# A change to a kernel

A Trainium2 kernel in raw Bass. Each change is traced through the code before it is run; then its result is given, and at the end why.

## The inputs

From the reference program:

~~~python
kernel_name = 'mk_recurrent_d1_jaxref_r4_57ef6a'
~~~

The reference program's inputs, by name, type and shape:

~~~text
L0_attn_x: float32 [4, 1024, 256]
L0_attn_Wq: float32 [256, 1024]
L0_attn_bq: float32 [1024]
L0_attn_Wkv: float32 [256, 256]
L0_attn_bkv: float32 [256]
L0_attn_Wo: float32 [1024, 256]
L0_ffn_router_w: float32 [256, 8]
L0_ffn_router_b: float32 [8]
L0_ffn_w1: float32 [8, 256, 1024]
L0_ffn_b1: float32 [8, 1024]
L0_ffn_w2: float32 [8, 1024, 256]
L0_ffn_b2: float32 [8, 256]
~~~

## The kernel

This version passes the check below. Parts that the changes do not touch are left out, as marked.

~~~python
from contextlib import ExitStack
import numpy as np
import concourse.bass as bass
from concourse import mybir
F32, F16, BF16, I32, U32 = (mybir.dt.float32, mybir.dt.float16, mybir.dt.bfloat16, mybir.dt.int32,
                            mybir.dt.uint32)
ALU, ACT, AX = mybir.AluOpType, mybir.ActivationFunctionType, mybir.AxisListType
ds = bass.ds
P = 128
WS = 64.0
EPS = 1e-5
MASKED = -3.0e38
FAR = -3.0e38
HEADS, HD = 8, 128
BLK = 256
PASSES = ((0, 0), (0, 1), (1, 0))
# ... lines 17 to 41 left out
        self.nc, self.at = nc, -(-at // 64) * 64
# ... lines 43 to 50 left out
def build(nc, x, wq, bq, wkv, bkv, wo, rw, rb, w1, b1, w2, b2, cst, pe, out):
    NB_, T, D = x.shape
    N = NB_ * T
    NT = N // P
    E, _, H = w1.shape
    DC, HT = D // P, H // P
    QT = T // P
    MOST = N // BLK
    TWIN = N // P - 1
    UNITS = 2 * N // P + E - 1
    NBLK = UNITS - TWIN
    C_TH, C_BL = C_E + E, C_E + E + 2 * MOST
    C_FU = C_BL + UNITS
    C_LN, C_TK = C_FU + NBLK, C_FU + NBLK + P
# ... lines 65 to 70 left out
    WE = 2 * W1 + 2 * W2
    B_Q, B_K = E * HT, E * HT + HEADS
    PIECES = 8
# ... lines 74 to 76 left out
    of = out.rearrange("b t d -> (b t) d").rearrange("(n p) d -> p n d", p=P)
    xp_d = nc.dram_tensor("xn_split", (N, 2 * D), F16, kind="Internal").ap()
    xp_v = xp_d.rearrange("(n p) d -> p n d", p=P)
    rows_d = nc.dram_tensor("expert_rows", (SLOTS, 2 * D), F16, kind="Internal").ap()
    y_d = nc.dram_tensor("expert_outputs", (SLOTS, D), F32, kind="Internal").ap()
    y_v = y_d.rearrange("(k p) d -> p k d", p=P)
    xT_d = nc.dram_tensor("xn_turned", (NB_ - 1, P, QT * 2 * DC * P), F16, kind="Internal").ap()
    wo_d = nc.dram_tensor("wo_split", (P, 2, HEADS, D), F16, kind="Internal").ap()
    def tensors(ctx):
        def pb(name, shape, dt):
            return ctx.enter_context(nc.psum_tensor(name, shape, dt))
        def sem(name):
            return ctx.enter_context(nc.semaphore(name))
        return pb, sem
# ... lines 91 to 94 left out
    blk_e = kept.take("blk_e", [P, NBLK], I32)
    bias = kept.take("bias", [P, E * HT + HEADS + 2], F32)
    id16 = kept.take("id16", [P, P], F16)
# ... lines 98 to 100 left out
    wkv_p = kept.take("wkv_p", [P, 2, DC, 2 * HD], F16)
# ... lines 102 to 104 left out
    rowx = [moe.take(f"rowx{i}", [P, 2 * D], F16) for i in range(4)]
    bxT = [moe.take(f"bxT{i}", [P, 2, 2 * DC, P], F16) for i in range(3)]
    table_at = moe.at - 2 * 2 * 2 * DC * P * 2
    w_at = moe.at
    w_p = moe.take("w_p", [P, E * WE], F16)
    y = [moe.take(f"y{i}", [P, 2, D], F32) for i in range(3)]
    wo_b = moe.take("wo_b", [P, 2, 2, D], F16)
# ... lines 112 to 119 left out
    half = Arena(nc, x_at + NT * D * 2)
    w_raw.append(half.take("a_w_raw1", [P, PIECES, 512], F32))
    assert half.at <= raw_end
    xTb_next = top.take("xTb_next", [P, QT, 2 * DC, P], F16)
    wq_late = top.take("wq_late", [P, 2 * DC * HEADS * HD], F16)
    whole = ExitStack()
    wl = [whole.enter_context(nc.semaphore(f"w_loaded{i}")) for i in range(2)]
    ws_, wh_, wd_ = (whole.enter_context(nc.semaphore(s)) for s in ("w_scaled", "w_high", "w_done"))
# ... lines 128 to 133 left out
    y_o = [whole.enter_context(nc.semaphore(f"y_stored{i}")) for i in range(3)]
    xk_ = whole.enter_context(nc.semaphore("xT_kept"))
    wk_ = whole.enter_context(nc.semaphore("wo_kept"))
    ld = [whole.enter_context(nc.semaphore(f"rows_in{i}")) for i in range(3)]
    eu_ = whole.enter_context(nc.semaphore("e_up"))
    AHEAD = 8
# ... lines 140 to 151 left out
    PLAIN = TWIN - (NBLK - TWIN)
    ORDER = list(range(PLAIN)) + [b for j in range(NBLK - TWIN) for b in (PLAIN + j, TWIN + j)]
# ... lines 154 to 156 left out
    FLOW = [m for n in range(NBLK) for m in units_of(n)]
    def places_of(n):
        at = sum(len(units_of(k)) for k in range(n))
        return range(at, at + len(units_of(n)))
    def loaded(n):
        return sum(16 * len(units_of(k)) for k in range(2, n + 1) if k % 3 == n % 3)
    def load(eng, n):
        if n >= 3:
            eng.wait_ge(eu_, 4 * (n - 3) + 4)
        for t, m in enumerate(places_of(n)):
# ... lines 167 to 186 left out
    def halves(p):
# ... lines 188 to 199 left out
        at = e * WE + 2 * W1 + (part - 4) * 4 * D
        both = w_p[:, at:at + 4 * D].rearrange("p (g b d) -> p b g d", b=2, d=D)
        return both[:, 0], both[:, 1], D
    def split(eng, p):
# ... lines 204 to 210 left out
        eng.tensor_scalar(full, full, WS, 1.0, ALU.mult, ALU.mult).then_inc(ws_, 1)
# ... lines 212 to 218 left out
    def first_low(eng, q):
        hi, lo, _ = halves(q)
        eng.wait_ge(wh0_, q + 1)
        eng.scalar_tensor_tensor(lo, raw_of(q), WS, hi, ALU.mult, ALU.subtract).then_inc(wd_, 1)
    def put_wo(eng, i):
        eng.dma_start(wo_d[:, :, 2 * i:2 * i + 2, :], wo_b[:, :, :, :]).then_inc(wk_, 16)
    with whole:
        front(nc, locals())
        attention(nc, locals())
GROUPS = ((7,), (6, 0), (5, 1), (4, 2), (3,))
BUF = (0, 1, 0, 1, 2)
BACK = (3, 3, 2, 2, 5)
PAIRS = (3, 0, 2, 1)
# ... lines 232 to 239 stand in the diff
        for k in range(5 * heads):
            n, i = k // 5, k % 5
            b = n // HEADS
            job, bank = None, "J"
            if n == 0:
                job, bank = (("V", 0, 0), ("V", 0, 1), ("Q", 2, 0), ("Q", 2, 1), None)[i], ("J", "O0", "O1", "J", "")[i]
            elif i in (0, 2) and n + 2 < heads:
# ... lines 247 to 253 left out
    def issued(self, k):
        return sum(1 for s in self.at if s < k)
    def turned(self, q):
        return sum(1 for p in range(q + 1) if self.order[p][0] != "V")
# ... lines 258 to 261 left out
def routing(v, ctx, sem, psU):
    T, QT, D, DC, E, NT, NBLK, UNITS, MOST, TWIN = (v[k] for k in ("T", "QT", "D", "DC", "E", "NT", "NBLK", "UNITS", "MOST", "TWIN"))
    SC, HT, PIECES, CW, C_TH, C_BL, C_FU, C_LN, C_TK, C_TRI, TRI = (v[k] for k in ("SC", "HT", "PIECES", "CW", "C_TH", "C_BL", "C_FU", "C_LN", "C_TK", "C_TRI", "TRI"))
    pos, who, gate, blk_e, bias, id16, idb, maskb, pe_sb = (v[k] for k in (
        "pos", "who", "gate", "blk_e", "bias", "id16", "idb", "maskb", "pe_sb"))
# ... lines 267 to 275 left out
    def sb(name, shape, dt):
        return area.take("a_" + name, shape, dt)
    c_sb = sb("tables", [P, CW], F32)
    x_all = v["x_all"]
    xp = sb("xp", [P, NT, 2, D], F16)
    xT = sb("xT", [P, NT - QT, 2 * DC, P], F16)
    dead = Arena(v["nc"], v["x_at"])
    oh_r = dead.take("a_oh_r", [P, CHUNKS, P, PER], F16)
    assert dead.at <= v["x_at"] + NT * D * 2
    oh_q = sb("oh_q", [P, CHUNKS, UNITS, PER], F16)
    L, L2, slot = (sb(s, [P, NT, E], F32) for s in ("L", "L2", "slot"))
    both, oh = (sb(s, [P, 2, NT, E], F32) for s in ("both", "oh"))
    cand, oh0, oh1 = both[:, 0], oh[:, 0], oh[:, 1]
    tri16 = sb("tri16", [P, PARTS, TRI], F16)
    tot16 = sb("tot16", [P, PARTS * P], F16)
    over = Arena(v["nc"], v["table_at"])
    lane16 = over.take("a_lane16", [P, P, PER], F16)
    unit16 = over.take("a_unit16", [P, UNITS, PER], F16)
    assert over.at <= v["w_at"]
    ids16 = sb("ids16", [P, NT], F16)
    r16 = sb("r16", [P, COLS], F16)
    q16 = sb("q16", [P, COLS], F16)
    up16 = sb("up16", [P, P], F16)
    one16 = sb("one16", [P, P], F16)
# ... lines 300 to 303 left out
    rw_p = sb("rw_p", [P, 2, DC, E], F16)
# ... lines 305 to 307 left out
    M16 = sb("M16", [P, NT * E], F16)
    m_ = [sb(f"m{i}", [P, NT], F32) for i in range(2)]
    at_ = sb("at", [P, 2, NT], F32)
# ... lines 311 to 315 left out
    cmpb = sb("cmpb", [P, max(NBLK, 2 * MOST) * E], F32)
    bf = sb("bf", [P, 2, NBLK], F32)
# ... lines 318 to 325 left out
    s_x = [sem(f"x_loaded{i}") for i in range(LOADS)]
    s_w = [sem(f"w_in{i}") for i in range(4)]
    (s_c, s_ct, s_br, s_pe, s_z, s_one, s_bn, s_var, s_sd, s_rs, s_xn, s_xh, s_ld, s_t, s_ea, s_ed, s_cc, s_tab) = map(sem, (
        "tables_in", "prefix_table_in", "biases_in", "positions_in", "zeroed", "ones", "stats", "variance", "std", "rstd",
        "xn", "xn_hi", "xn_lo", "turned", "out_by_act", "out_by_dve", "casts", "tables_cast"))
    (s_b, s_bz, s_rh, s_rl, s_lg, s_ch, s_pos, s_diff, s_pick, s_tot, s_t16, s_cnt, s_e, s_oh, s_sp) = map(sem, (
        "bias_turned", "bias_kept", "rw_hi", "rw_lo", "logits", "chain", "slots_known",
        "top_diff", "picked", "totals", "totals_kept", "counted", "exp_diff", "one_hot", "slots_placed"))
    def before(p, some):
        return sum(1 for i in range(p + 1) if i in some)
    def turned(p):
        return xTb_next[:, 2 * p:2 * p + 2] if p < QT // 2 else xT[:, 2 * p - QT:2 * p - QT + 2]
# ... lines 338 to 344 left out
    def on_tensor(eng):
        def turn(p):
# ... lines 347 to 349 left out
            bank = turn_bank[p % 4].bitcast(F16)
            for t in range(2):
                for h in range(2):
                    for c in range(DC):
                        at = (4 * t + 2 * h + c) * P
                        mm = eng.transpose(bank[:, at:at + P], xp[:, 2 * p + t, h, c * P:(c + 1) * P], id16[:, :])
            mm.then_inc(s_t, 1)
        def logits(p):
# ... lines 358 to 360 left out
            for i in range(2):
                t, k = 2 * p + i, 0
                for a, b in PASSES:
                    for c in range(DC):
                        mm = eng.matmul(psL[:, t * E:(t + 1) * E], turned(p)[:, i, 2 * a + c, :], rw_p[:, b, c, :],
                                        start=(k == 0), stop=(k == 3 * DC - 1))
                        k += 1
            if p == TWOS - 1:
                mm.then_inc(s_lg, 1)
        def counts():
            eng.wait_ge(s_one, 1)
            eng.wait_ge(s_pick, 1)
            for h in range(PARTS):
                mm = eng.matmul(psJ[:, h * P:(h + 1) * P], M16[:, h * P:(h + 1) * P], one16[:, :], start=True, stop=True)
            mm.then_inc(s_tot, 1)
# ... lines 376 to 380 left out
        def place(s):
            eng.wait_ge(s_oh, s + 1)
            for j in range(PER):
                mm = eng.matmul(psJ[:, 0:UNITS], oh_r[:, s, :, j], oh_q[:, s, :, j],
                                start=(s == 0 and j == 0), stop=(s == CHUNKS - 1 and j == PER - 1))
            if s == CHUNKS - 1:
                mm.then_inc(s_sp, 1)
# ... lines 388 to 401 left out
    def on_scalar(eng):
        def high(p):
            eng.wait_ge(s_xn, p + 1)
            sl = slice(2 * p, 2 * p + 2)
            eng.activation(xp[:, sl, 0, :], x_all[:, sl, :], ACT.Copy).then_inc(s_xh, 1)
        def out(p):
            eng.wait_ge(s_t, p + 1)
            eng.activation(turned(p).rearrange("p t h n -> p (t h n)"), turn_bank[p % 4].bitcast(F16), ACT.Copy).then_inc(s_ea, 1)
# ... lines 410 to 413 left out
        for dst, src in ((rw_s[:, :, :], rw.rearrange("(c p) e -> p c e", p=P)),
# ... lines 415 to 418 left out
            eng.dma_start(dst, src).then_inc(s_br, 16)
# ... lines 420 to 423 left out
        for dst, src in ((id16[:, :], c_sb[:, 0:P]), (idb[:, :], c_sb[:, 0:P]), (maskb[:, :], c_sb[:, P:2 * P]),
                         (up16[:, :], c_sb[:, 2 * P:3 * P])):
            eng.activation(dst, src, ACT.Copy).then_inc(s_cc, 1)
        eng.wait_ge(s_br, 80)
        eng.activation(rw_p[:, 0], rw_s[:, :, :], ACT.Copy, scale=WS).then_inc(s_rh, 1)
        for k in range(2):
            sl = slice(k * HALF, (k + 1) * HALF)
            for p in range(k * TWOS // 2, (k + 1) * TWOS // 2):
                if p == k * TWOS // 2:
                    eng.wait_ge(s_var, k + 1)
                    eng.activation(rs[:, 0, sl], mv[:, sl, 1], ACT.Sqrt, bias=eps[:, :]).then_inc(s_sd, 1)
                high(p)
                if p >= 2 and p - 2 not in OUT_DVE:
                    out(p - 2)
                if p == 7:
                    eng.wait_ge(s_b, 1)
                    eng.activation(bias[:, 0:E * HT], psJ[:, 0:E * HT], ACT.Copy).then_inc(s_bz, 1)
                    eng.activation(bias[:, E * HT:ROWS - 1], psJ[:, E * HT:ROWS - 1], ACT.Copy, scale=SC).then_inc(s_bz, 1)
                    eng.activation(bias[:, ROWS - 1:], psJ[:, ROWS - 1:ROWS], ACT.Copy).then_inc(s_bz, 1)
# ... lines 443 to 446 left out
        for dst, src in ((tri16[:, :, :], c_sb[:, C_TRI:].rearrange("p (h t) -> p h t", t=TRI)),
                         (lane16[:, :, :], lanes.unsqueeze(2).to_broadcast([P, P, PER])),
                         (unit16[:, :, :], units.unsqueeze(2).to_broadcast([P, UNITS, PER])), (ids16[:, :], ids)):
            eng.activation(dst, src, ACT.Copy).then_inc(s_tab, 1)
# ... lines 451 to 458 left out
    def on_vector(eng):
# ... lines 460 to 470 left out
        def variance(n1, sl):
# ... lines 472 to 475 left out
            step(eng.tensor_scalar(mv[:, sl, 0], mv[:, sl, 0], 0.5, None, ALU.mult))
            link(eng.tensor_tensor(rs[:, 1, sl], rs[:, 1, sl], rs[:, 1, sl], ALU.mult))
            link(eng.tensor_scalar(rs[:, 1, sl], rs[:, 1, sl], 0.25, None, ALU.mult))
            eng.scalar_tensor_tensor(mv[:, sl, 1], rs[:, 2, sl], 1.0 / D, rs[:, 1, sl], ALU.mult, ALU.add).then_inc(s_var, 1)
        def rstd(k, sl):
# ... lines 481 to 483 left out
            link(eng.tensor_tensor(rs[:, 3, sl], rs[:, 2, sl], rs[:, 2, sl], ALU.mult))
            link(eng.tensor_tensor(rs[:, 3, sl], rs[:, 3, sl], rs[:, 1, sl], ALU.mult))
            link(eng.tensor_scalar(rs[:, 3, sl], rs[:, 3, sl], -0.5, 1.5, ALU.mult, ALU.add))
            eng.tensor_tensor(rs[:, 0, sl], rs[:, 2, sl], rs[:, 3, sl], ALU.mult).then_inc(s_rs, 1)
            eng.wait_ge(s_rs, k)
        def normal(p):
            for t in (2 * p, 2 * p + 1):
                a = eng.tensor_scalar(x_all[:, t, :], x_all[:, t, :], mv[:, t, 0:1], rs[:, 0, t:t + 1], ALU.subtract, ALU.mult)
# ... lines 492 to 496 left out
        def out(p):
            eng.wait_ge(s_t, p + 1)
            eng.tensor_copy(turned(p).rearrange("p t h n -> p (t h n)"), turn_bank[p % 4].bitcast(F16)).then_inc(s_ed, 1)
# ... lines 500 to 508 left out
        def choose(i):
            src, hot = ((L, oh0), (L2, oh1))[i]
            if i == 0:
                eng.wait_ge(s_lg, 1)
                link(eng.scalar_tensor_tensor(L[:, :, :], psL.rearrange("p (n e) -> p n e", e=E), 1.0 / WS,
                                              rbb[:, :].unsqueeze(1).to_broadcast([P, NT, E]), ALU.mult, ALU.add))
            link(eng.tensor_reduce(m_[i][:, :], src[:, :, :], AX.X, ALU.max))
            link(eng.tensor_tensor(cand[:, :, :], src[:, :, :], wide_e(m_[i][:, :]), ALU.is_lt))
            link(eng.scalar_tensor_tensor(cand[:, :, :], cand[:, :, :], float(E), numbers, ALU.mult, ALU.add))
            link(eng.tensor_reduce(ix[i][:, :], cand[:, :, :], AX.X, ALU.min))
            link(eng.tensor_tensor(hot[:, :, :], numbers, wide_e(ix[i][:, :]), ALU.is_equal))
            if i == 0:
                link(eng.scalar_tensor_tensor(L2[:, :, :], oh0[:, :, :], FAR, L[:, :, :], ALU.mult, ALU.add))
# ... lines 522 to 525 left out
        def gates():
# ... lines 527 to 529 left out
            step(eng.tensor_tensor(gate[:, 1, :], ex[:, 0, :], gate[:, 0, :], ALU.mult))
        def blocks():
# ... lines 532 to 542 left out
            step(eng.tensor_scalar(first[:, :], se[1][:, 1, E - 1:E], 2.0, 2.0 * TWIN, ALU.mult, ALU.max))
            step(eng.tensor_scalar(ends[:, :], se[1][:, 1, :], 2.0, None, ALU.mult))
            step(eng.tensor_scalar(lim[:, :], nbl[:, 1, :], float(BLK), None, ALU.mult))
            link(eng.tensor_tensor(se[0][:, :, :], se[1][:, :, :], nbl[:, :, :], ALU.subtract))
            link(eng.scalar_tensor_tensor(move[:, :], se[0][:, 0, :], first[:, :], ends[:, :], ALU.add, ALU.subtract))
        def ranks():
# ... lines 549 to 551 left out
            step(eng.scalar_tensor_tensor(slot[:, :, :], row(se[0][:, 1, :]), float(BLK), rank, ALU.mult, ALU.add))
            link(eng.tensor_tensor(cand[:, :, :], rank, row(lim[:, :]), ALU.is_ge))
            link(eng.tensor_tensor(cand[:, :, :], cand[:, :, :], row(move[:, :]), ALU.mult))
            link(eng.scalar_tensor_tensor(slot[:, :, :], cand[:, :, :], float(P), slot[:, :, :], ALU.mult, ALU.add))
        def slots():
            link(eng.tensor_tensor(both[:, :, :, :], oh[:, :, :, :], slot[:, :, :].unsqueeze(1).to_broadcast([P, 2, NT, E]), ALU.mult))
            link(eng.tensor_reduce(at_[:, :, :], both[:, :, :, :], AX.X, ALU.add))
# ... lines 559 to 561 left out
            eng.scalar_tensor_tensor(r16[:, :], q16[:, :], -float(P), at_[:, :, :].rearrange("p i n -> p (i n)"),
                                     ALU.mult, ALU.add).then_inc(s_pos, 1)
            eng.wait_ge(s_pos, 1)
        def owners():
            cb = cmpb[:, 0:NBLK * E].rearrange("p (k e) -> p k e", e=E)
            ones = NBLK - TWIN
            step(eng.tensor_scalar(last[:, :], se[1][:, 0, :], first[:, :], None, ALU.add))
            link(eng.tensor_tensor(cb, c_sb[:, C_FU:C_FU + NBLK].unsqueeze(2).to_broadcast([P, NBLK, E]),
                                   ends[:, :].unsqueeze(1).to_broadcast([P, NBLK, E]), ALU.is_ge))
            link(eng.tensor_reduce(bf[:, 0, :], cb, AX.X, ALU.add))
            link(eng.tensor_tensor(cb[:, 0:ones], c_sb[:, C_FU + TWIN:C_FU + NBLK].unsqueeze(2).to_broadcast([P, ones, E]),
                                   last[:, :].unsqueeze(1).to_broadcast([P, ones, E]), ALU.is_ge))
            step(eng.tensor_reduce(bf[:, 1, TWIN:], cb[:, 0:ones], AX.X, ALU.add))
            link(eng.scalar_tensor_tensor(bf[:, 0, :], bf[:, 0, :], float(E), bf[:, 0, :], ALU.is_lt, ALU.mult))
            link(eng.tensor_tensor(bf[:, 0, TWIN:], bf[:, 0, TWIN:], bf[:, 1, TWIN:], ALU.add))
            eng.tensor_scalar(blk_e[:, :], bf[:, 0, :], float(E - 1), None, ALU.min).then_inc(v["own_"], 1)
        def one_hots(s):
# ... lines 579 to 583 left out
            eng.tensor_tensor(oh_q[:, s], oh_q[:, s], ids16[:, c:c + PER].unsqueeze(1).to_broadcast([P, UNITS, PER]),
                              ALU.mult).then_inc(s_oh, 1)
# ... lines 586 to 593 left out
        for g in (5, 6, 7):
            stats(g)
            if g == 5:
                eng.wait_ge(s_rh, 1)
                eng.scalar_tensor_tensor(rw_p[:, 1], rw_s[:, :, :], WS, rw_p[:, 0], ALU.mult, ALU.subtract).then_inc(s_rl, 1)
# ... lines 599 to 632 left out
    def on_sync(eng):
# ... lines 634 to 639 left out
        for g in range(4):
            low_done(eng, 4 * g + 3)
            eng.dma_start(xp_v[:, g * QT:(g + 1) * QT, :], xp[:, g * QT:(g + 1) * QT].rearrange("p n h d -> p n (h d)")).then_inc(xs_, 16)
# ... lines 643 to 647 left out
        for b in range(3):
# ... lines 649 to 651 left out
            eng.dma_start(xT_d[b], xT[:, b * QT:(b + 1) * QT].rearrange("p t h n -> p (t h n)")).then_inc(v["xk_"], 16)
# ... lines 653 to 655 left out
def experts(v, ctx, sem, psU, psY):
    D, DC, E, HT, H, W1, W2, WE, NBLK, UNITS = (v[k] for k in ("D", "DC", "E", "HT", "H", "W1", "W2", "WE", "NBLK", "UNITS"))
    blk_e, bias, w_p, bxT, b2, y_v, ld, up_ = (v[k] for k in ("blk_e", "bias", "w_p", "bxT", "b2", "y_v", "ld", "eu_"))
# ... lines 659 to 661 left out
    wd_, PIECES, AHEAD, QT, y_o, y = (v[k] for k in ("wd_", "PIECES", "AHEAD", "QT", "y_o", "y"))
    R, U, PAIR = 2 * P, 6, HT // 2
    area = Arena(v["nc"], v["moe_at"])
    sb = area.take
    b2b = sb("b2b", [P, E * D], F32)
    h32 = [sb(f"h32_{i}", [P, 2, R], F32) for i in range(4)]
    hp = [sb(f"hp{i}", [P, 2, HT, R], F16) for i in range(2)]
    assert area.at <= v["top_at"]
    b_l = sem("b2_in")
    (rl_, hh_, hl_, dn_, yb_) = map(sem, ("e_relu", "e_hi", "e_lo", "e_down", "e_rows"))
# ... lines 672 to 692 left out
    def on_tensor(eng):
# ... lines 694 to 696 left out
        def up(n, g, k):
            w, tiles = PAIR * n + g // 2, len(units_of(n))
            a, b = PASSES[k // DC]
            c = k % DC
            mm = eng.matmul(psU[w % U][:, g % 2, 0:tiles * P].rearrange("p (t r) -> p t r", t=tiles),
                            weight(n, a * W1 + c * H + g * P, P), bxT[n % 3][:, 0:tiles, 2 * b + c, :],
                            start=(k == 0), stop=(k == 3 * DC - 1))
            if g % 2 and k == 3 * DC - 1:
                mm.then_inc(up_, 1)
        def down(n, t, g, k):
            a, b = PASSES[k]
            mm = eng.matmul(psY[n % 2][:, t, :], hp[n % 2][:, a, g, t * P:(t + 1) * P],
                            weight(n, 2 * W1 + (2 * g + b) * D, D),
                            start=(g == 0 and k == 0), stop=(g == HT - 1 and k == 2))
            if t == len(units_of(n)) - 1 and g == HT - 1 and k == 2:
                mm.then_inc(dn_, 1)
        def rooms(n, g):
            if n < NBLK and g % 2 == 0 and PAIR * n + g // 2 >= U:
# ... lines 715 to 719 left out
        for n in range(NBLK + 1):
            if n < NBLK:
# ... lines 722 to 731 left out
            even = n < NBLK and twin and len(units_of(n)) == 2
            for g in range(HT):
# ... lines 734 to 741 left out
                for k in range(3 * DC):
                    if 0 < n < NBLK and not even:
# ... lines 744 to 748 left out
                known = min(NBLK, n + 2 + max(0, n - 8))
                if g in (2, PAIR) and len(es) < known - (g == 2):
                    es.append(expert(eng, len(es)))
    def on_scalar(eng):
        def store(n):
            eng.wait_ge(yb_, n + 1)
            m, tiles = units_of(n)[0], len(units_of(n))
            eng.dma_start(y_v[:, m:m + tiles, :], y[n % 3][:, 0:tiles, :]).then_inc(y_o[n % 3], 16)
        eng.wait_ge(v["own_"], 1)
        for n in range(NBLK):
            e = expert(eng, n)
            rows = len(units_of(n)) * P
            for q in range(PAIR):
# ... lines 762 to 765 left out
                for g in range(2):
                    a = eng.activation(h32[w % 4][:, g, 0:rows], psU[w % U][:, g, 0:rows], ACT.Relu,
                                       bias=bias[:, ds(e * HT + 2 * q + g, 1)], scale=1.0 / WS)
# ... lines 769 to 771 left out
            if n + 3 < NBLK:
# ... lines 773 to 775 left out
        for n in range(NBLK - 2, NBLK):
            store(n)
    def on_vector(eng):
# ... lines 779 to 788 left out
        def rows(n):
# ... lines 790 to 792 left out
            if n >= 3:
                eng.wait_ge(y_o[n % 3], 16 * (n // 3))
            eng.wait_ge(dn_, n + 1)
            tiles = len(units_of(n))
            eng.scalar_tensor_tensor(y[n % 3][:, 0:tiles, :], psY[n % 2][:, 0:tiles, :], 1.0 / WS,
                                     b2b[:, ds(e * D, D)].unsqueeze(1).to_broadcast([P, tiles, D]),
                                     ALU.mult, ALU.add).then_inc(yb_, 1)
# ... lines 800 to 802 left out
        for n in range(NBLK):
# ... lines 804 to 807 left out
        rows(NBLK - 2)
        rows(NBLK - 1)
# ... lines 810 to 821 left out
def front(nc, v):
    with ExitStack() as ctx:
        def sem(name):
            return ctx.enter_context(nc.semaphore(name))
        psU = [ctx.enter_context(nc.psum_tensor(f"psU{i}", [P, 2, 2 * P], F32)) for i in range(6)]
        psY = [ctx.enter_context(nc.psum_tensor(f"psY{i}", [P, 2, 2 * P], F32)) for i in range(2)]
        route, expert = routing(v, ctx, sem, psU), experts(v, ctx, sem, psU, psY)
        block = ctx.enter_context(nc.Block())
        @block.tensor
        def _(eng):
# ... lines 832 to 834 left out
        def _(eng):
# ... lines 836 to 838 left out
        def _(eng):
# ... lines 840 to 842 left out
        def _(eng):
            route[3](eng)
            expert[3](eng)
        @block.sync
        def _(eng):
            route[4](eng)
            expert[4](eng)
def attention(nc, v):
    T, QT, D, DC, E, NT, NBLK, UNITS = (v[k] for k in ("T", "QT", "D", "DC", "E", "NT", "NBLK", "UNITS"))
# ... lines 852 to 858 stand in the diff
    jobs = Jobs(NH)
    B_V, X_PARTS = B_K + 1, 8
    seq = list(range(TILES, NT)) + list(range(TILES))
    turn_of = {c: s for s, c in enumerate(seq)}
    with ExitStack() as ctx:
        area = Arena(nc, v["late_at"])
        def pb(name, shape, dt):
            return ctx.enter_context(nc.psum_tensor("b_" + name, shape, dt))
        def sem(name):
            return ctx.enter_context(nc.semaphore("b_" + name))
        def sb(name, shape, dt):
            return area.take("b_" + name, shape, dt)
        many = 2
        kp = [sb(f"kp{i}", [P, 2, T], F16) for i in range(2)]
        vp = [sb(f"vp{i}", [P, 2, QT, HD], F16) for i in range(2)]
        xr = [sb(f"x_row{i}", [P, D], F32) for i in range(3)]
        xTb = [v["xTb_next"], sb("xTb_other", [P, QT, 2 * DC, P], F16)]
        wo_p = sb("wo", [P, 2, HEADS, D], F16)
        q_at = area.at
        Q = [sb(f"Q{i}", [P, 2, T], F16) for i in range(3)]
        ph = [sb(f"ph{i}", [P, 2 * T], F16) for i in range(4)]
        yg = [sb(f"yg{i}", [P, 2, D], F32) for i in range(3)]
        fb = [sb(f"f{i}", [P, D], F32) for i in range(2)]
# ... lines 882 to 888 stand in the diff
        assert area.at <= v["top_at"]
        over = Arena(nc, q_at)
# ... lines 891 to 902 stand in the diff
        yl = [sem(f"y_in{i}") for i in range(3)]
        xq = [sem(f"x_in{i}") for i in range(3)]
        xo = [sem(f"x_out{i}") for i in range(3)]
# ... lines 906 to 911 stand in the diff
        @block.tensor
        def _(eng):
            def proj(out, lhs, rhs):
                k = 0
                for a, b in PASSES:
                    for c in range(DC):
                        mm = eng.matmul(out, lhs(a, c), rhs(b, c), start=(k == 0), stop=(k == 3 * DC - 1))
                        k += 1
                return mm
            def project(kind, m, j, bank):
# ... lines 922 to 925 left out
                if kind == "V":
                    for t in range(4):
                        mm = proj(bank[:, t * P:(t + 1) * P], lambda a, c: xb[:, 4 * j + t, 2 * a + c, :],
                                  lambda a, c: wkv_p[:, a, c, HD:2 * HD])
                    return mm
# ... lines 931 to 933 left out
            def scores(n, i):
                k = 5 * n + i
                if k == 0:
                    eng.wait_ge(pl_, 4)
                if k == 5:
                    eng.wait_ge(pl_, 6)
                if k >= BACK[i]:
                    eng.wait_ge(ex_, k - BACK[i] + 1)
                if i == 0 and n >= 2:
                    eng.wait_ge(jl_, jobs.count("Q", n))
                if i == 0 and n and n % HEADS == 0:
                    eng.wait_ge(jl_, jobs.count("K", n // HEADS))
                if i == 4 and k - 3 in jobs.at and jobs.bank[jobs.at[k - 3]] == "S":
                    eng.wait_ge(jl_, jobs.at[k - 3] + 1)
                kb = kp[n // HEADS % many]
                for u in GROUPS[i]:
                    o = GROUP_OF[u][1]
                    w_all = (u + 1) * P
                    for lo in range(0, w_all, 512):
                        w = min(512, w_all - lo)
                        last = lo + w == w_all
                        dst = psS[BUF[i]][:, (o + lo) // 512, (o + lo) % 512:(o + lo) % 512 + w]
                        for kk, (a, c) in enumerate(PASSES):
                            mm = eng.matmul(dst, Q[n % 3][:, a, u * P:(u + 1) * P], kb[:, c, lo:lo + w],
                                            start=(kk == 0), stop=(kk == 2 and not last))
                        if last:
# ... lines 960 to 984 stand in the diff
                    for kk, (a, e) in enumerate(PASSES):
                        mm = eng.matmul(psJ[:, 0:D], outs[b % many][:, a, h, t * P:(t + 1) * P], wo_p[:, e, h, :],
                                        start=(h == 0 and kk == 0), stop=(h == HEADS - 1 and kk == 2))
                mm.then_inc(om_, 1)
            def rows_out(j, h0, h1):
                ob = outs[(NH // HEADS - 1) % many]
                for i in (2 * j, 2 * j + 1):
                    dst = row_bank[j][:, (i % 2) * D:(i % 2 + 1) * D]
                    for h in range(h0, h1):
                        for kk, (a, e) in enumerate(PASSES):
                            mm = eng.matmul(dst, ob[:, a, h, i * P:(i + 1) * P], wo_p[:, e, h, :],
                                            start=(i == 2 * j and h == 0 and kk == 0),
                                            stop=(i == 2 * j + 1 and h == HEADS - 1 and kk == 2))
                if h1 == HEADS:
                    mm.then_inc(ob_, 1)
            for c, (kind, m, j) in enumerate((("K", 0, 0), ("K", 0, 1), ("Q", 0, 0), ("Q", 0, 1), ("Q", 1, 0), ("Q", 1, 1))):
                project(kind, m, j, pre_bank[c]).then_inc(pm_, 1)
            for n in range(NH):
                for i in range(5):
                    k = 5 * n + i
                    scores(n, i)
                    if n and i:
                        values(n - 1, i - 1)
                    if k in jobs.at:
                        q = jobs.at[k]
                        if jobs.freed(q):
                            eng.wait_ge(jl_, jobs.freed(q))
                        if jobs.bank[q] == "S":
                            eng.wait_ge(ex_, 5 * n)
                        if n == 0:
                            eng.wait_ge(pl_, {"J": 4, "O0": 5, "O1": 6}[jobs.bank[q]])
                        if i == 0 and n >= HEADS + 2:
                            eng.wait_ge(ot_, n - HEADS - 1)
                        project(*jobs.order[q], job_bank[jobs.bank[q]]).then_inc(jm_, 1)
# ... lines 1019 to 1040 stand in the diff
            def expo(k):
                eng.wait_ge(mx_, k + 1)
                if k >= 3:
                    eng.wait_ge(lo_, k - 2)
                for x, u in enumerate(GROUPS[k % 5]):
                    i, o, w = wide(u)
                    at = 2 * (k % 4) + x
# ... lines 1048 to 1060 stand in the diff
                if kind == "V":
                    eng.wait_ge(jm_, q + 1)
                    eng.activation(vp[m % many][:, 0, 4 * j:4 * j + 4, :], bank.rearrange("p (t n) -> p t n", n=P),
                                   ACT.Copy, scale=1.0 / WS).then_inc(jh_, 1)
                else:
                    dst, col = (kp[m % many], B_K) if kind == "K" else (Q[m % 3], B_Q + m % HEADS)
                    eng.wait_ge(jp_, jobs.turned(q))
                    eng.activation(dst[:, 0, j * 512:(j + 1) * 512], bank, ACT.Identity,
                                   bias=bias[:, col:col + 1]).then_inc(jh_, 1)
            def high(k):
                eng.wait_ge(rc_, k + 1)
                if k >= 4:
                    eng.wait_ge(tp[k % 4], landed(k - 4))
                for x, u in enumerate(GROUPS[k % 5]):
                    _, o, w = wide(u)
                    at = 2 * (k % 4) + x
                    a = eng.activation(ph[k % 4][:, 2 * o:2 * o + w], pr[k % 3][:, o:o + w], ACT.Copy, scale=rrec[:, at:at + 1])
                a.then_inc(ha_, 1)
# ... lines 1079 to 1084 left out
            def next_x(b, part):
                if b >= 2 and part == 0:
                    eng.wait_ge(jm_, jobs.count("Q", HEADS * (b - 1) - 1))
# ... lines 1088 to 1092 left out
                eng.activation(thb[s % 2][:, :], fb[s % 2][:, :], ACT.Tanh, scale=0.5).then_inc(th_, 1)
            for c, (kind, m, j) in enumerate((("K", 0, 0), ("K", 0, 1), ("Q", 0, 0), ("Q", 0, 1), ("Q", 1, 0), ("Q", 1, 1))):
                eng.wait_ge(pt_, c + 1)
                dst, col = (kp[0], B_K) if kind == "K" else (Q[m], B_Q + m)
                eng.activation(dst[:, 0, j * 512:(j + 1) * 512], pre_bank[c], ACT.Identity,
                               bias=bias[:, col:col + 1]).then_inc(pa_, 1)
            for k in range(LAST + 2):
# ... lines 1100 to 1111 stand in the diff
                    if i == 1:
                        weigh(seq[n - 1])
                    if i == 3:
# ... lines 1115 to 1122 stand in the diff
                eng.wait_ge(pm_, c + 1)
                eng.scalar_tensor_tensor(pre_bank[c], pre_bank[c], SC / WS, pe_sb[:, j * 512:(j + 1) * 512],
                                         ALU.mult, ALU.add).then_inc(pt_, 1)
            def pre_low(c, dst, col, j):
                eng.wait_ge(pa_, c + 1)
                eng.scalar_tensor_tensor(dst[:, 1, j * 512:(j + 1) * 512], pre_bank[c], bias[:, col:col + 1],
                                         dst[:, 0, j * 512:(j + 1) * 512], ALU.add, ALU.subtract).then_inc(pl_, 1)
            def maxima(k):
                eng.wait_ge(sc_, k + 1)
                for x, u in enumerate(GROUPS[k % 5]):
                    i, o, w = wide(u)
# ... lines 1134 to 1136 left out
                a.then_inc(mx_, 1)
            def job_positions(q):
                kind, m, j = jobs.order[q]
                if kind != "V":
                    bank = job_bank[jobs.bank[q]]
                    eng.wait_ge(jm_, q + 1)
                    eng.scalar_tensor_tensor(bank, bank, SC / WS, pe_sb[:, j * 512:(j + 1) * 512],
                                             ALU.mult, ALU.add).then_inc(jp_, 1)
            def job_low(q):
                kind, m, j = jobs.order[q]
                bank = job_bank[jobs.bank[q]]
                eng.wait_ge(jh_, q + 1)
                if kind == "V":
                    sl = slice(4 * j, 4 * j + 4)
                    eng.scalar_tensor_tensor(vp[m % many][:, 1, sl, :], bank.rearrange("p (t n) -> p t n", n=P), 1.0 / WS,
                                             vp[m % many][:, 0, sl, :], ALU.mult, ALU.subtract).then_inc(jl_, 1)
                else:
                    dst, col = (kp[m % many], B_K) if kind == "K" else (Q[m % 3], B_Q + m % HEADS)
                    sl = slice(j * 512, (j + 1) * 512)
                    eng.scalar_tensor_tensor(dst[:, 1, sl], bank, bias[:, col:col + 1], dst[:, 0, sl],
                                             ALU.add, ALU.subtract).then_inc(jl_, 1)
            def reciprocals(k):
                eng.wait_ge(ex_, k + 1)
# ... lines 1160 to 1180 stand in the diff
                eng.wait_ge(u0_, s + 1)
                eng.scalar_tensor_tensor(fb[s % 2][:, :], yg[s % 3][:, 1, :], gate[:, 1, c:c + 1], fb[s % 2][:, :],
                                         ALU.mult, ALU.add).then_inc(f_, 1)
            def gated(c):
                s = turn_of[c]
                eng.wait_ge(th_, s + 1)
                if 2 <= c < TILES:
                    eng.wait_ge(oa_, c - 1)
                dst = Gb[c % 2][:, :] if c < TILES else GD[:, c - TILES, :]
                eng.scalar_tensor_tensor(dst, thb[s % 2][:, :], 1.0, fb[s % 2][:, :], ALU.add, ALU.mult).then_inc(G_, 1)
            def o_gated(c):
                g = Gb[c % 2][:, :]
                eng.wait_ge(G_, turn_of[c] + 1)
                eng.wait_ge(om_, c + 1)
                eng.scalar_tensor_tensor(g, psJ[:, 0:D], 0.5 / WS, g, ALU.mult, ALU.mult).then_inc(ot_, 1)
# ... lines 1196 to 1199 left out
                    pre_low(c - 1, *pre[c - 1])
            pre_low(5, *pre[5])
            for k in range(LAST + 2):
                n, i = k // 5, k % 5
                if i == 0 and n >= HEADS + 2:
                    o_gated(n - HEADS - 2)
                if k - 1 in jobs.at:
# ... lines 1207 to 1214 stand in the diff
                    job_low(jobs.at[k - 1])
                if k >= 2:
                    low(k - 2)
                if k < LAST and n:
                    if i == 2:
                        whole_f(seq[n - 1])
                    if i == 4:
                        gated(seq[n - 1])
            def closing(s):
                j = PAIRS[s]
                g = GD[:, 2 * j:2 * j + 2, :].rearrange("p i d -> p (i d)")
                eng.wait_ge(ob_, s + 1)
                eng.scalar_tensor_tensor(g, row_bank[j], 0.5 / WS, g, ALU.mult, ALU.mult).then_inc(of_, 1)
            whole_f(TILES - 1)
# ... lines 1229 to 1239 stand in the diff
            eng.wait_ge(xf_, 16)
            eng.wait_ge(of_, 4)
# ... lines 1242 to 1257 stand in the diff
                    eng.wait_ge(f_, s - 2)
                for i in range(2):
                    eng.indirect_dma_start(yg[s % 3][:, i, :], None, y_d, bass.IndirectOffsetOnAxis(ap=pos[:, i, c:c + 1], axis=0)
                                           ).then_inc(yl[s % 3], 16)
            def added(c):
                eng.wait_ge(ot_, c + 1)
                eng.wait_ge(xq[c % 3], 16 * (c // 3 + 1))
                eng.tensor_tensor(xr[c % 3][:, :], Gb[c % 2][:, :], xr[c % 3][:, :], ALU.add).then_inc(oa_, 1)
            for i, o in enumerate(v["y_o"]):
# ... lines 1267 to 1274 stand in the diff
                    fetch(seq[n])
            added(TILES - 1)
            eng.wait_ge(xf_, 16)
            for s in range(3):
                j = PAIRS[s]
                eng.wait_ge(of_, s + 1)
                eng.tensor_tensor(fin[:, 2 * j:2 * j + 2, :], GD[:, 2 * j:2 * j + 2, :], fin[:, 2 * j:2 * j + 2, :],
                                  ALU.add).then_inc(fo_, 1)
        @block.sync
        def _(eng):
            def turn(k):
                i, n = k % 5, k // 5
                eng.wait_ge(lo_, k + 1)
                if n:
# ... lines 1289 to 1295 stand in the diff
            def inputs(c):
                if c >= 3:
                    eng.wait_ge(xo[c % 3], 16 * (c // 3))
# ... lines 1299 to 1304 stand in the diff
                    turn(k - 2)
                if i == 1 and n >= HEADS + 1:
                    inputs(n - HEADS - 1)
                if i == 3 and n >= HEADS + 2:
                    stored(n - HEADS - 2)
            eng.wait_ge(sc_, LAST)
            eng.dma_start(fin[:, :, :], xf[:, TILES:, :]).then_inc(xf_, 16)
            for c in (TILES - 2, TILES - 1):
                stored(c)
            for s in range(4):
                j = PAIRS[s]
# ... lines 1316 to 1342 left out
~~~

## The check

Each version is built for the chip and then run in the instruction-level simulator with its race detector on. The run must end, and the outputs must be finite and agree with the reference within bounds. A version can fail by a data race, a semaphore race, a deadlock, NaN or inf, wrong values, a read of memory that it has not written, or a refusal by the build. The simulator fills memory that was never written with NaN and refuses most reads of bytes that still belong to an earlier tile.

## Change 1, to the kernel above

~~~diff
--- before.py
+++ after.py
@@ -232,8 +232,6 @@
 GROUP_OF = {u: (i, sum(w + 1 for w in g[:g.index(u)]) * P) for i, g in enumerate(GROUPS) for u in g}
 def landed(k):
     return 16 * sum(len(GROUPS[j % 5]) for j in range(k % 4, k + 1, 4))
-def shared(k, some):
-    return sum(1 for j in range(k + 1) if j % 5 in some)
 class Jobs:
     def __init__(self, heads):
         self.at, self.order, self.bank = {}, [], []
@@ -852,7 +850,6 @@
     SC, HT, B_Q, B_K, W1, W2, WE, PIECES = (v[k] for k in ("SC", "HT", "B_Q", "B_K", "W1", "W2", "WE", "PIECES"))
     pos, gate, bias, idb, maskb, pe_sb = (v[k] for k in ("pos", "gate", "bias", "idb", "maskb", "pe_sb"))
     wkv_p, xT_d, y_d, xf, of, wq_p = (v[k] for k in ("wkv_p", "xT_d", "y_d", "xf", "of", "wq_late"))
-    BY_ACT = (0, 2)
     NH = 4 * HEADS
     TILES = NT - QT
     LAST = 5 * NH
@@ -882,7 +879,7 @@
         thb = [sb(f"th{i}", [P, D], F32) for i in range(2)]
         Gb = [sb(f"G{i}", [P, D], F32) for i in range(2)]
         outs = [sb(f"outs{i}", [P, 2, HEADS, T], F16) for i in range(2)]
-        pT = [sb(f"pT{u}", [P, 2 * (u + 1), P], F16) for u in range(QT)]
+        pT = [sb(f"pT{g}", [P, 2 * (4 * g + 3), P], F16) for g in range(QT // 2)]
         pr = [sb(f"pr{i}", [P, T], F32) for i in range(3)]
         nmax, rsum, rrec = (sb(s, [P, 8], F32) for s in ("nmax", "rsum", "rrec"))
         GD = sb("G_last", [P, QT, D], F32)
@@ -891,12 +888,13 @@
         fin = over.take("b_x_last", [P, QT, D], F32)
         psS = [pb("psS0", [P, 2, 512], F32), pb("psS1", [P, 2, 512], F32), pb("psS2", [P, 1, 512], F32)]
         psO = [pb(f"psO{i}", [P, 512], F32) for i in range(2)]
+        o_bank = [t[:, :].rearrange("p (g q) -> p g q", q=2 * P) for t in psO]
         psJ = pb("psJ", [P, 512], F32)
         row_bank = [psS[0][:, 0, :], psS[0][:, 1, :], psS[1][:, 0, :], psS[1][:, 1, :]]
         pre_bank = [psS[1][:, 0, :], psS[1][:, 1, :], psS[2][:, 0, :], psJ[:, :], psO[0][:, :], psO[1][:, :]]
         job_bank = {"J": psJ[:, :], "O0": psO[0][:, :], "O1": psO[1][:, :], "S": psS[2][:, 0, :]}
-        (pm_, pt_, pa_, pl_, sc_, mx_, ex_, rc_, ha_, hb_, lo_, pv_, ah_, al_, jm_, jp_, jh_, jl_, om_, ob_, of_) = map(sem, (
-            "pre_matmul", "pre_unscaled", "pre_hi", "pre_lo", "scores", "maxima", "exponentials", "reciprocals", "p_hi_act", "p_hi_pool", "p_lo",
+        (pm_, pt_, pa_, pl_, sc_, mx_, ex_, rc_, ha_, lo_, pv_, ah_, al_, jm_, jp_, jh_, jl_, om_, ob_, of_) = map(sem, (
+            "pre_matmul", "pre_unscaled", "pre_hi", "pre_lo", "scores", "maxima", "exponentials", "reciprocals", "p_hi", "p_lo",
             "values", "o_hi", "o_lo", "job_matmul", "job_pe", "job_hi", "job_lo", "o_rows", "bank_rows", "bank_out"))
         tp = [sem(f"turned{i}") for i in range(4)]
         xl = [sem(f"xT_in{i}") for i in range(2)]
@@ -906,6 +904,9 @@
         u0_, f_, th_, G_, ot_, oa_, xf_, fo_, fl_, wol = map(sem, (
             "f_first", "f_whole", "f_tanh", "f_gated", "o_gated", "o_added", "x_last_in", "last_out", "last_pair_out", "wo_in"))
         block = ctx.enter_context(nc.Block())
+        def o_half(n, half, a):
+            o = outs[n // HEADS % many][:, a, n % HEADS, :].rearrange("p (g q) -> p g q", q=2 * P)
+            return o[:, 1:3, :] if half else o[:, 0:4:3, :]
         def wide(u):
             i, o = GROUP_OF[u]
             return i, o, (u + 1) * P
@@ -960,25 +961,30 @@
                             mm = eng.matmul(dst[:, w - P:w], idb[:, :], maskb[:, :], start=False, stop=True)
                 mm.then_inc(sc_, 1)
             def values(n, s):
-                w, g = 4 * n + s, PAIRS[s]
-                if w >= 2:
-                    eng.wait_ge(al_, w - 1)
+                g = PAIRS[s]
+                if n and s % 2 == 0:
+                    eng.wait_ge(al_, 2 * (n - 1) + s // 2 + 1)
                 if n % HEADS == 0 and s == 0:
                     eng.wait_ge(jl_, jobs.count("Q", 2) if n == 0 else jobs.count("V", n // HEADS))
                 vb = vp[n // HEADS % many]
                 for u in (2 * g, 2 * g + 1):
                     k = 5 * n + GROUP_OF[u][0]
                     eng.wait_ge(tp[k % 4], landed(k))
-                    for j in range(u + 1):
-                        for kk, (a, c) in enumerate(PASSES):
-                            mm = eng.matmul(psO[w % 2][:, (u % 2) * P:(u % 2 + 1) * P], vb[:, a, j, :], pT[u][:, c * (u + 1) + j, :],
-                                            start=(j == 0 and kk == 0), stop=(j == u and kk == 2))
+                u, dst = 2 * g, o_bank[s // 2][:, g // 2, :]
+                both = dst.rearrange("p (t q) -> p t q", q=P)
+                for j in range(u + 1):
+                    for kk, (a, c) in enumerate(PASSES):
+                        at, hop = c * (u + 1) + j, 2 * (u + 1) + c
+                        eng.matmul(both, vb[:, a, j, :], pT[g][:, at:at + hop + 1:hop, :], start=(j == 0 and kk == 0), stop=False)
+                for kk, (a, c) in enumerate(PASSES):
+                    mm = eng.matmul(dst[:, P:2 * P], vb[:, a, u + 1, :], pT[g][:, 2 * (u + 1) + c * (u + 2) + u + 1, :],
+                                    start=False, stop=(kk == 2))
                 mm.then_inc(pv_, 1)
             def o_tile(c):
                 t, b = c % QT, c // QT
                 if c == 0:
                     eng.wait_ge(wol, 16)
-                eng.wait_ge(al_, 4 * HEADS * (b + 1))
+                eng.wait_ge(al_, 2 * HEADS * (b + 1))
                 if c:
                     eng.wait_ge(ot_, c)
                 for h in range(HEADS):
@@ -1019,22 +1025,25 @@
                     if i == 4 and n > HEADS:
                         eng.wait_ge(jl_, jobs.issued(k + 1))
                         o_tile(n - HEADS - 1)
+            eng.wait_ge(ex_, LAST - 2)
+            eng.wait_ge(al_, 2 * (NH - 2))
+            rows_out(0, 0, HEADS - 2)
             o_tile(TILES - 1)
             eng.wait_ge(ex_, LAST - 1)
-            eng.wait_ge(al_, 4 * (NH - 1))
+            eng.wait_ge(al_, 2 * (NH - 1))
+            rows_out(0, HEADS - 2, HEADS - 1)
             rows_out(3, 0, HEADS - 1)
-            rows_out(0, 0, HEADS - 1)
             values(NH - 1, 0)
             values(NH - 1, 1)
             rows_out(2, 0, HEADS - 1)
+            eng.wait_ge(al_, 2 * (NH - 1) + 1)
             for s in (0, 1):
-                eng.wait_ge(al_, 4 * (NH - 1) + s + 1)
                 rows_out(PAIRS[s], HEADS - 1, HEADS)
             values(NH - 1, 2)
             values(NH - 1, 3)
             rows_out(1, 0, HEADS - 1)
+            eng.wait_ge(al_, 2 * NH)
             for s in (2, 3):
-                eng.wait_ge(al_, 4 * (NH - 1) + s + 1)
                 rows_out(PAIRS[s], HEADS - 1, HEADS)
         @block.scalar
         def _(eng):
@@ -1048,13 +1057,11 @@
                     a = eng.activation(pr[k % 3][:, o:o + w], psS[BUF[i]][:, :, :].rearrange("p a n -> p (a n)")[:, o:o + w], ACT.Exp,
                                        bias=nmax[:, at:at + 1], accum_out=rsum[:, at:at + 1])
                 a.then_inc(ex_, 1)
-            def o_high(n, s):
-                g = PAIRS[s]
-                if n >= 2 * HEADS and n % HEADS == 0 and s == 0:
+            def o_high(n, half):
+                if n >= 2 * HEADS and n % HEADS == 0 and half == 0:
                     eng.wait_ge(om_, n - HEADS)
-                eng.wait_ge(pv_, 4 * n + s + 1)
-                eng.activation(outs[n // HEADS % many][:, 0, n % HEADS, 2 * g * P:2 * (g + 1) * P],
-                               psO[(4 * n + s) % 2][:, 0:2 * P], ACT.Identity, bias=bias[:, B_V:B_V + 1]).then_inc(ah_, 1)
+                eng.wait_ge(pv_, 4 * n + 2 * half + 2)
+                eng.activation(o_half(n, half, 0), o_bank[half], ACT.Identity, bias=bias[:, B_V:B_V + 1]).then_inc(ah_, 1)
             def job_high(q):
                 kind, m, j = jobs.order[q]
                 bank = job_bank[jobs.bank[q]]
@@ -1100,12 +1107,12 @@
                 n, i = k // 5, k % 5
                 if k - 1 in jobs.at:
                     job_high(jobs.at[k - 1])
-                if 1 <= k <= LAST and (k - 1) % 5 in BY_ACT:
+                if 1 <= k <= LAST:
                     high(k - 1)
                 if k < LAST:
                     expo(k)
-                    if n and i:
-                        o_high(n - 1, i - 1)
+                    if n and i in (2, 4):
+                        o_high(n - 1, i // 4)
                 if k < LAST and i in (1, 3) and n % HEADS < 4 and n + HEADS < NH:
                     next_x(n // HEADS + 1, n % HEADS * 2 + i // 2)
                 if k < LAST and n:
@@ -1115,8 +1122,8 @@
                         tanh(seq[n - 1])
             weigh(TILES - 1)
             tanh(TILES - 1)
-            for s in range(4):
-                o_high(NH - 1, s)
+            for half in range(2):
+                o_high(NH - 1, half)
         @block.vector
         def _(eng):
             def unscale(c, j):
@@ -1160,21 +1167,16 @@
                 at = slice(2 * (k % 4), 2 * (k % 4) + len(GROUPS[k % 5]))
                 eng.reciprocal(rrec[:, at], rsum[:, at]).then_inc(rc_, 1)
             def low(k):
-                if k % 5 in BY_ACT:
-                    eng.wait_ge(ha_, shared(k, BY_ACT))
-                else:
-                    eng.wait_ge(hb_, k + 1 - shared(k, BY_ACT))
+                eng.wait_ge(ha_, k + 1)
                 for x, u in enumerate(GROUPS[k % 5]):
                     _, o, w = wide(u)
                     at = 2 * (k % 4) + x
                     a = eng.scalar_tensor_tensor(ph[k % 4][:, 2 * o + w:2 * o + 2 * w], pr[k % 3][:, o:o + w], rrec[:, at:at + 1],
                                                  ph[k % 4][:, 2 * o:2 * o + w], ALU.mult, ALU.subtract)
                 a.then_inc(lo_, 1)
-            def o_low(n, s):
-                g = PAIRS[s]
-                eng.wait_ge(ah_, 4 * n + s + 1)
-                o = outs[n // HEADS % many][:, :, n % HEADS, 2 * g * P:2 * (g + 1) * P]
-                eng.scalar_tensor_tensor(o[:, 1], psO[(4 * n + s) % 2][:, 0:2 * P], bias[:, B_V:B_V + 1], o[:, 0],
+            def o_low(n, half):
+                eng.wait_ge(ah_, 2 * n + half + 1)
+                eng.scalar_tensor_tensor(o_half(n, half, 1), o_bank[half], bias[:, B_V:B_V + 1], o_half(n, half, 0),
                                          ALU.add, ALU.subtract).then_inc(al_, 1)
             def whole_f(c):
                 s = turn_of[c]
@@ -1207,8 +1209,8 @@
                     job_positions(jobs.at[k - 1])
                 if 1 <= k <= LAST:
                     reciprocals(k - 1)
-                if k <= LAST and (k - 1) // 5 >= 1 and (k - 1) % 5:
-                    o_low((k - 1) // 5 - 1, (k - 1) % 5 - 1)
+                if 6 <= k <= LAST and (k - 1) % 5 in (2, 4):
+                    o_low((k - 1) // 5 - 1, (k - 1) % 5 // 4)
                 if k < LAST:
                     maxima(k)
                 if k - 1 in jobs.at:
@@ -1229,11 +1231,9 @@
             gated(TILES - 1)
             o_gated(TILES - 1)
             o_low(NH - 1, 0)
-            o_low(NH - 1, 1)
             closing(0)
             closing(1)
-            o_low(NH - 1, 2)
-            o_low(NH - 1, 3)
+            o_low(NH - 1, 1)
             closing(2)
             closing(3)
             j = PAIRS[3]
@@ -1242,16 +1242,6 @@
             eng.tensor_tensor(fin[:, 2 * j:2 * j + 2, :], GD[:, 2 * j:2 * j + 2, :], fin[:, 2 * j:2 * j + 2, :], ALU.add).then_inc(fl_, 1)
         @block.gpsimd
         def _(eng):
-            def high(k):
-                eng.wait_ge(rc_, k + 1)
-                if k >= 4:
-                    eng.wait_ge(tp[k % 4], landed(k - 4))
-                for x, u in enumerate(GROUPS[k % 5]):
-                    _, o, w = wide(u)
-                    at = 2 * (k % 4) + x
-                    a = eng.tensor_scalar(ph[k % 4][:, 2 * o:2 * o + w], pr[k % 3][:, o:o + w], rrec[:, at:at + 1], 1.0,
-                                          ALU.mult, ALU.mult)
-                a.then_inc(hb_, 1)
             def fetch(c):
                 s = turn_of[c]
                 if s >= 3:
@@ -1267,8 +1257,6 @@
                 eng.wait_ge(o, 16 * len(range(i, NBLK, 3)))
             for k in range(LAST + 3):
                 n, i = k // 5, k % 5
-                if 1 <= k <= LAST and (k - 1) % 5 not in BY_ACT:
-                    high(k - 1)
                 if i == 1 and n >= HEADS + 2:
                     added(n - HEADS - 2)
                 if i == 3 and n < NH:
@@ -1289,7 +1277,8 @@
                     eng.wait_ge(pv_, 4 * (n - 1) + (1, 2, 3, 4, 4)[i])
                 for u in GROUPS[i]:
                     _, o, w = wide(u)
-                    eng.dma_start_transpose(pT[u][:, :, :], ph[k % 4][:, 2 * o:2 * o + 2 * w]).then_inc(tp[k % 4], 16)
+                    at = u % 2 * 2 * u
+                    eng.dma_start_transpose(pT[u // 2][:, at:at + 2 * (u + 1), :], ph[k % 4][:, 2 * o:2 * o + 2 * w]).then_inc(tp[k % 4], 16)
             def stored(c):
                 eng.wait_ge(oa_, c + 1)
                 eng.dma_start(of[:, c, :], xr[c % 3][:, :]).then_inc(xo[c % 3], 16)
@@ -1299,6 +1288,8 @@
                 eng.dma_start(xr[c % 3][:, :], xf[:, c, :]).then_inc(xq[c % 3], 16)
             eng.wait_ge(v["wk_"], 64)
             eng.dma_start(wo_p[:, :, :, :], v["wo_d"]).then_inc(wol, 16)
+            for i, o in enumerate(v["y_o"]):
+                eng.wait_ge(o, 16 * len(range(i, NBLK, 3)))
             for k in range(LAST + 2):
                 n, i = k // 5, k % 5
                 if k >= 2:
~~~

### Trace

1. Hunks in order.
   - `shared` and `BY_ACT` go.
   - `pT` becomes four pair buffers of `2 * (4 * g + 3)` tiles.
   - `o_bank` views each `psO` as [P, 2, 256]; `hb_` goes; `o_half` views `outs`.
   - `values` writes pair g to `o_bank[s // 2][:, g // 2]`, with two query tiles per matmul and new `al_` waits. `o_tile` counts `al_` by twos.
   - The tensor tail splits `rows_out(0, ...)` and moves its first part ahead of `o_tile(TILES - 1)`.
   - `o_high`, `o_low` work per half at i in (2, 4). All of `high` is on scalar and `low` waits `ha_`.
   - The vector tail has two `o_low` calls; gpsimd loses `high`.
   - `turn` writes into pair buffers; sync gains waits on `y_o`.

2. Sizes. `PAIRS` and `GROUPS` give QT = 8. Old `pT` is 2*(1+...+8) = 72 tiles; new is 6+14+22+30 = 72 tiles of 256 bytes. No growth. The semaphore tuple has 20 names and 20 strings.

3. Does `turn` place tiles where `values` reads? Even u = 2g: `at` = 0, 4g+2 tiles. Odd u = 2g+1: `at` = 2u = 4g+2, 4g+4 tiles, ending at 8g+6, exactly the size. In `values` with u = 2g, the even tile is c(u+1)+j and the odd tile is 2(u+1)+c(u+2)+j. The difference is 2(u+1)+c, equal to `hop`. For g = 3, c = 1, j = 6: at = 13, hop = 15, tiles 13 and 28; 14+1*8+6 = 28. The slice `13:29:15` gives two tiles and stays below 30. The remaining odd diagonal tile for c = 1 is 14+8+7 = 29, the last. The output `both` is [P, 2, 128] against a moving operand [P, 2, 128], 256 columns in one bank: legal.

4. PSUM bits. Does the start for s = 1 harm s = 0 in the same bank? The Trainium skill (PSUM) says `first_mm` clears bits of the whole bank, not data. Pair 3 is finished in issue order before pair 0 starts, and nothing adds to it afterwards. Within a pair, start covers all 256 columns, the next matmuls add, and the odd-only matmuls find bits set. The even columns never see stop=True. `last_mm` behaves as 0, and `scores` already does the same: the wide chunk has stop=False and only `dst[:, w - P:w]` stops, before u = 0 starts in that bank. Closed.

5. Output mapping. Half 0: s = 0, g = 3 goes to slot 1; s = 1, g = 0 to slot 0; `o[:, 0:4:3]` gives g 0, 3. Half 1: g = 2 in slot 1, g = 1 in slot 0; `o[:, 1:3]` gives 1, 2. Correct.

6. Bank handover. `o_high(n, half)` waits `pv_` ≥ 4n+2half+2, so both pairs are in. `o_low` waits `ah_` ≥ 2n+half+1. `values(n, 0)` waits `al_` ≥ 2(n-1)+1, `values(n, 2)` waits 2(n-1)+2; s = 1 and 3 follow on the same engine. For n = 0 there is no `al_` wait, but O0 and O1 were used by jobs of head 0; s = 0 waits `jobs.count("Q", 2)`, whose jobs include both. A PE write never meets a scalar or vector read of the same bank.

7. Loop placement. Scalar: k = 5n+2 gives half 0, k = 5n+4 gives half 1. Vector: k = 5n+3 and 5n+5. k = 5 is excluded by `6 <= k`; the first is k = 8 for `o_low(0, 0)`; k = 160 gives `o_low(30, 1)`; the tail does head 31. `values(n-1, 2)` at tensor k = 5n+3 needs `o_low(n-2, 1)`, vector k = 5n, before its `maxima`. `o_tile(0)` at n = 9 needs `al_` 16, reached at vector k = 45. No cycle.

8. Can all of `high` on scalar close a loop? `high(k-1)` at scalar k waits `rc_` ≥ k, from vector k before `maxima(k)`, and transposes of k-5. `turn(5m+1)` needs `values(m-1, 1)` at tensor 5m+2, while scalar waits for it only at 5m+6; groups 2 and 3 need tensor 5m+3 and 5m+4 against scalar 5m+7 and 5m+8. `expo(k)` needs `low(k-3)`, vector k-1, whose `ha_` ≥ k-2 comes from scalar k-2. Closed. `ph[k % 4]` is protected by `landed(k - 4)`. `rrec` of k-4 is overwritten after `low(k-4)` on the vector, and `low` waited for `high`.

9. `pT` reuse. `turn` waits `pv_` 4(n-1)+(1,2,3,4,4). u = 7 is read by s = 0, u = 6 and 0 by s up to 1, u = 5 and 1 by s up to 2, u = 4 and 2 by s up to 3, u = 3 by s = 3. Merged matmuls read the same pair in the same s, and both `tp` waits come before them. The transposes stay on sync, one stream.

10. What did gpsimd `high` order that now vanishes? Gpsimd waited `y_o` first, so `hb_` carried the end of the expert stores of `y` to `low(1)`, `turn(1)` and later. The new sync waits put every `turn` after those stores, with the same totals; `outs` writes follow through `tp` and `pv_`. Does `ph[1]` or `ph[3]`, now written by scalar with no such wait, lie over `y`? `late_at` and the start of `moe` are left out. If both start together, with H = 1024 and E = 8 as the piece layout suggests, `y` starts at 4+6+128 = 138 KiB. `ph` takes 47 to 63 KiB, while `outs` ends at 139 and `pT` at 157 KiB. Then `y` lies over `pT` and the end of `outs[1]`, both guarded. For `ph[1]`, the 6 KiB of `y` could not fit inside its 4 KiB without a neighbour, and `ph[0]`, `ph[2]` were already unguarded. `ph[3]` rests on the estimate.

11. Gpsimd paced more loosely: `fetch` keeps `f_` ≥ s-2 before `yg[s % 3]`, `added` keeps `ot_` and `xq`. `y_o` is still waited before `y_d` is read.

12. Tail. `rows_out(0, 0, 6)` reads heads 24 to 29, needing `al_` ≥ 60. It writes psS[0] bank 0, last used by k = 157; `ex_` ≥ 158 covers `expo(157)`, itself after `maxima(157)`. Head 30 follows `al_` ≥ 62. The intervening `o_tile` writes `psJ`, so the bits of row bank 0 stand. `ex_` ≥ 159 covers psS[1]. Head 31: `al_` 63 serves pairs 3 and 0 (half 0), 64 serves 2 and 1. The vector runs `o_low(31, 0)`, `closing(0)`, `closing(1)`, `o_low(31, 1)`; `ob_` 1 and 2 need only half 0. No deadlock, and `start` occurs once per row bank.

13. Weighing: indices, counts and bank handovers close. The riskiest new access is the early transpose into `pT` over `y`, closed by the sync loop `eng.wait_ge(o, 16 * len(range(i, NBLK, 3)))`. A residual doubt is the hidden arena offset and the builder's handling of stepped slices. The forecast is a pass.

Verdict before the run: it passes the check (chance of passing: 86 in 100).

### Result

The version passed the check. It also gave the right result on a Trainium2 chip.

## Why change 1 passed

A near version failed with a data race:

~~~text
RaceCondition: Single-core race (core 0)
WRITE(b_pT2_22668) without proper synchronization with prior op READ(y2_71) that updates y_stored2 to 208, but this WRITE only waited on y_stored2 >= 192. Both are SDMA packets (numbered per (queue, engine) ring, over the whole run, in the order their producers registered them): prior is packets on HWDGE queue of Activation (qActDynamicHW) engines 0,1,2,3,4,5,6,7,8,9,10,11,12,13,14,15 (#113 on engine 0); current is packets on HWDGE queue of SP (qSPDynamicHW) engines 0,1,2,3,4,5,6,7,8,9,10,11,12,13,14,15 (#156 on engine 0): different DMA queues, and nothing but a waited semaphore orders packets [cut]
[cut]
~~~

From that version to this one:

~~~diff
--- before.py
+++ after.py
@@ -972,12 +972,12 @@
                     eng.wait_ge(tp[k % 4], landed(k))
                 u, dst = 2 * g, o_bank[s // 2][:, g // 2, :]
-                for kk, (a, c) in enumerate(PASSES):
-                    eng.matmul(dst[:, P:2 * P], vb[:, a, u + 1, :], pT[g][:, 2 * (u + 1) + c * (u + 2) + u + 1, :],
-                               start=(kk == 0), stop=False)
                 both = dst.rearrange("p (t q) -> p t q", q=P)
                 for j in range(u + 1):
                     for kk, (a, c) in enumerate(PASSES):
                         at, hop = c * (u + 1) + j, 2 * (u + 1) + c
-                        mm = eng.matmul(both, vb[:, a, j, :], pT[g][:, at:at + hop + 1:hop, :], start=False, stop=(j == u and kk == 2))
+                        eng.matmul(both, vb[:, a, j, :], pT[g][:, at:at + hop + 1:hop, :], start=(j == 0 and kk == 0), stop=False)
+                for kk, (a, c) in enumerate(PASSES):
+                    mm = eng.matmul(dst[:, P:2 * P], vb[:, a, u + 1, :], pT[g][:, 2 * (u + 1) + c * (u + 2) + u + 1, :],
+                                    start=False, stop=(kk == 2))
                 mm.then_inc(pv_, 1)
             def o_tile(c):
@@ -1289,4 +1289,6 @@
             eng.wait_ge(v["wk_"], 64)
             eng.dma_start(wo_p[:, :, :, :], v["wo_d"]).then_inc(wol, 16)
+            for i, o in enumerate(v["y_o"]):
+                eng.wait_ge(o, 16 * len(range(i, NBLK, 3)))
             for k in range(LAST + 2):
                 n, i = k // 5, k % 5
~~~

The easiest place to break was the early transposes into `pT`, which share SBUF with the expert buffers `y`. In the kernel before the change, gpsimd waited on `y_o` before its first `high`. `low(1)` waited `hb_`, and `turn(1)` and later waited `lo_`, so those transposes inherited the end of the expert stores. The change deletes that `high` and `hb_`, and the chain goes with them.

The sync queue now waits itself before any `turn`: `eng.wait_ge(o, 16 * len(range(i, NBLK, 3)))`.

The near version lacks this loop. Its message names WRITE(b_pT2) on the SP queue against READ(y2) on the Activation queue. The write had seen `y_stored2` at 192 where the last store brings 208. That is 13 stores of 16, the total the loop waits for at i = 2; the 12th is covered by `rows`' `y_o` wait, likely the inherited one. The first transpose into `pT[2]` is `turn(2)`, u = 5.

The rule is the message's "different DMA queues, and nothing but a waited semaphore orders packets". The Trainium skill (DMA) agrees that only the full completion count shows that data has landed. The reordered start in `values` is not named by the message, and no run of that order alone is shown.

The trace in hindsight. Step 10 decided it: it found the ordering lost with `hb_` and the sync loop that restores it.

Its placement was a guess on left-out offsets, and false: "4+6+128 = 138 KiB" gives `y` 138 to 144 KiB, so y2 is 142 to 144, while `pT[2]` would be 139 + 1.5 + 3.5 = 144 to 149.5. These do not meet, yet the message shows that they do. The estimate therefore cannot settle `ph[3]`, a scalar write that has no `y_o` wait. The message does: y2 meets `pT[2]`, the 64 KiB of `outs` lie between `ph` and `pT`, and `y` spans only 6 KiB, so `y` cannot reach any `ph`. Step 10's argument for `ph[1]` did not use the estimate and stands. The race-detector pass agrees.

The recounts of tiles, `al_` totals and tail waits hold. The doubt about stepped slices is settled by the build.

To carry over. When work moves off an engine and its semaphore goes, list the earlier waits that the semaphore carried to DMA queues writing reused SBUF, and check that each such queue still waits for the full completion count.
